# A change to a kernel

A Trainium2 kernel in Tile for eight cores. Each change is traced through the code before it is run; then its result is given, and at the end why.

## The inputs

From the reference program:

~~~python
kernel_name = 'mk_adj_ffn_d1_adj_r2_994187'
~~~

The reference program's inputs, by name, type and shape, before any split over the cores:

~~~text
x: bfloat16 [8192, 128]
adj: bfloat16 [8192, 8192]
L0_gnn_W: bfloat16 [128, 128]
L0_ffn_ln1_w: bfloat16 [128]
L0_ffn_ln2_w: bfloat16 [128]
L0_ffn_wq: bfloat16 [128, 128]
L0_ffn_wk: bfloat16 [64, 128]
L0_ffn_wv: bfloat16 [64, 128]
L0_ffn_wo: bfloat16 [128, 128]
L0_ffn_router_w: bfloat16 [8, 128]
L0_ffn_w1: bfloat16 [8, 341, 128]
L0_ffn_w2: bfloat16 [8, 128, 341]
L0_ffn_w3: bfloat16 [8, 341, 128]
~~~

## The kernel

This version passes the check below.

~~~python
from contextlib import ExitStack
import ml_dtypes
import numpy as np
import concourse.bass as bass
from concourse import mybir
F32 = mybir.dt.float32
F16 = mybir.dt.float16
BF16 = mybir.dt.bfloat16
F8 = mybir.dt.float8e4
ACTF = mybir.ActivationFunctionType
ALU = mybir.AluOpType
AXX = mybir.AxisListType.X
NT, NC, NB = 8192, 8, 8
HID, NE = 341, 8
HF = HID * NE
NK = 22
PAIRS = [(t, e) for e in range(NE) for t in range(NK) if max(128 * t, HID * e) < min(128 * t + 128, HID * e + HID)]
NP = len(PAIRS)
SPLIT = [t for t in range(NK) if 128 * t // HID != min(128 * t + 127, HF - 1) // HID]
assert NP == NK + len(SPLIT)
WHERE = {(t, e): NK + SPLIT.index(t) if t in SPLIT and e > 128 * t // HID else t for t, e in PAIRS}
N_AT = 16
def input_shard_spec():
    return {}
def _tables():
    inv = 1.0 / 10000.0 ** (np.arange(0, 32, 2, dtype=np.float32) / 32)
    fr = np.outer(np.arange(NT, dtype=np.float32), inv)
    emb = np.concatenate([fr, fr], axis=-1).astype(np.float32)
    rope = np.zeros((NC, 128, NB, 2, 128), np.float32)
    for c in range(NC):
        for j, f in enumerate((np.cos, np.sin)):
            rope[c, :, :, j] = np.tile(f(emb[c::8]).T, (4, 1)).reshape(128, NB, 128)
    mask = np.zeros((NC, 128, 2, 2, 2, 32), np.float32)
    k = np.arange(128)
    key = 8 * (k % 16) + k // 16
    for c in range(NC):
        m = (key[:, None] <= 8 * np.arange(16)[None] + c).astype(np.float32)
        mask[c, :, :, 0, :, :16] = m[:, None, None]
        mask[c, :, :, 0, :, 16:] = 1.0
        mask[c, :, :, 1, :, 16:] = m[:, None, None]
    r, cc = np.arange(128)[:, None], np.arange(NC)[:, None, None]
    t, k = np.divmod(np.arange(1024), 128)
    ktok = 8 * (16 * t + k % 16) + k // 16
    neg = np.where(ktok[None, None] <= 8 * r[None] + cc, 0.0, -1e30).astype(ml_dtypes.bfloat16)
    cst = np.zeros((128, NP + 2), np.float32)
    for n, (t, e) in enumerate(PAIRS):
        h = 128 * t + np.arange(128)
        cst[:, n] = (h >= HID * e) & (h < HID * e + HID)
    dup = (np.arange(128) // 32) % 2
    cst[:, NP] = dup
    cst[:, NP + 1] = 1.0 - 2.0 * dup
    return rope.reshape(NC, 128, NB * 256), mask.reshape(NC, 128, 256).astype(ml_dtypes.bfloat16), cst, neg
def _gnn_order():
    t_in = [4.3 + 1.59 * (n + 1) for n in range(4 * NB)]
    s_ok = [1e9] * NB
    free, slot, ready, left = list(range(N_AT)), {}, {}, {}
    todo = [(i, b) for i in range(NB) for b in range(NB)]
    order, t, n = [], 4.3, 0
    while n < 4 * NB or todo:
        if n < 4 * NB and t_in[n] <= t and free:
            i, q = divmod(n, 4)
            slot[i, q] = free.pop(0)
            t += 1.1
            ready[i, q] = t + 1.4
            left[i, q] = 2
            if q == 3:
                s_ok[i] = t + (7.0 if i < NB - 1 else 4.0)
            order.append(("T", i, q))
            n += 1
            continue
        for i, b in todo:
            if ready.get((i, b // 2), 1e9) <= t and s_ok[b] <= t:
                todo.remove((i, b))
                t += 0.55
                order.append(("P", i, b))
                left[i, b // 2] -= 1
                if not left[i, b // 2]:
                    free.append(slot[i, b // 2])
                break
        else:
            t += 0.05
    return order, slot
def kernel(tc, ins, outs):
    nc = tc.nc
    out = outs[0]
    rope_np, mask_np, cst_np, neg_np = _tables()
    rope_d = nc.inline_tensor(rope_np, name="rope_tab")
    mask_d = nc.inline_tensor(mask_np, name="mask_tab")
    cst_d = nc.inline_tensor(cst_np, name="cst_tab")
    neg_d = nc.inline_tensor(neg_np, name="neg_tab")
    id_d = nc.inline_tensor(np.eye(128, dtype=np.float32), name="eye_tab")
    pid = nc.sync.partition_id()
    x_src = ins["x"][:, :].rearrange("(a p c) d -> c p a d", c=NC, p=128)[bass.ds(pid, 1)].rearrange("o p a d -> (o p) a d")
    a_src = ins["adj"][:, :].rearrange("(a p c) j -> c a p j", c=NC, p=128)[bass.ds(pid, 1)]
    rope_src = rope_d[:, :, :][bass.ds(pid, 1)].rearrange("o p (a f) -> (o p) a f", a=NB)
    out_v = out[:, :].rearrange("(a p c) d -> a p c d", p=128, c=NC)
    es = ExitStack()
    with es:
        sb = es.enter_context(tc.sbuf_pool(name="sb", bufs=1))
        wk = wk0 = es.enter_context(tc.sbuf_pool(name="wk", bufs=2))
        ps = es.enter_context(tc.psum_pool(name="ps", bufs=1))
        def ps_s(shape, dt=F32, name="s"):
            return ps.tile(shape, dt, name=name, tag="s", bufs=2)
        def ps_m(shape, dt=F32, name="m"):
            return ps.tile(shape, dt, name=name, tag="m", bufs=1)
        x_bf = sb.tile([128, NB, 128], BF16, name="x_bf")
        nc.sync.dma_start(out=x_bf[:], in_=x_src)
        idf = sb.tile([128, 128], F32, name="idf")
        nc.scalar.dma_start(out=idf[:], in_=id_d[:, :])
        wg_n = sb.tile([128, 128], BF16, name="wg_n")
        nc.scalar.dma_start(out=wg_n[:], in_=ins["L0_gnn_W"][:, :])
        cst = sb.tile([128, NP + 2], F32, name="cst")
        nc.scalar.dma_start(out=cst[:], in_=cst_d[:, :])
        wq_n = sb.tile([128, 128], BF16, name="wq_n")
        nc.scalar.dma_start(out=wq_n[:], in_=ins["L0_ffn_wq"][:, :])
        wkv_n = sb.tile([128, 128], BF16, name="wkv_n")
        nc.scalar.dma_start(out=wkv_n[0:64, :], in_=ins["L0_ffn_wk"][:, :])
        nc.scalar.dma_start(out=wkv_n[64:128, :], in_=ins["L0_ffn_wv"][:, :])
        wo_n = sb.tile([128, 128], BF16, name="wo_n")
        nc.scalar.dma_start(out=wo_n[:], in_=ins["L0_ffn_wo"][:, :])
        rw_n = sb.tile([8, 128], BF16, name="rw_n")
        nc.scalar.dma_start(out=rw_n[:], in_=ins["L0_ffn_router_w"][:, :])
        ln_n = sb.tile([128, 2], BF16, name="ln_n")
        nc.scalar.dma_start(out=ln_n[:, 0:1], in_=ins["L0_ffn_ln1_w"].rearrange("(c o) -> c o", o=1))
        nc.scalar.dma_start(out=ln_n[:, 1:2], in_=ins["L0_ffn_ln2_w"].rearrange("(c o) -> c o", o=1))
        mask = sb.tile([128, 8, 32], BF16, name="mask")
        idb = sb.tile([128, 128], BF16, name="idb")
        nc.vector.tensor_copy(idb[:], idf[:])
        idh = sb.tile([128, 128], F16, name="idh")
        nc.vector.tensor_copy(idh[:], idf[:])
        mhalf = sb.tile([128, 8], F32, name="mhalf")
        nc.gpsimd.memset(mhalf[:], -0.5)
        late = {"e": sb.tile([128, 9], F32, name="ebase")}
        nc.gpsimd.memset(late["e"][:, 0:8], float(np.e))
        nc.gpsimd.memset(late["e"][:, 8:9], -1.0)
        def powm(o, i, n):
            nc.gpsimd.tensor_tensor(o, i, mhalf[:, :n], ALU.pow)
        S_all = [sb.tile([128, NC, 128], F16, name=f"S{a}") for a in range(NB)]
        S_own = [sb.tile([128, 128], F16, name=f"So{a}") for a in range(NB)]
        KV = [sb.tile([128, NC, 192], F16, name=f"KV{a}") for a in range(NB)]
        KV_own = [sb.tile([128, 192], F16, name=f"KVo{a}") for a in range(NB)]
        Kp = [sb.tile([128, 8, 128], F16, name=f"Kp{a}") for a in range(NB)]
        QT = sb.tile([128, NB, 2, 128], F16, name="QT")
        V = [sb.tile([128, 8, 2, 33], F16, name=f"V{a}") for a in range(NB)]
        for a in range(NB):
            nc.gpsimd.memset(V[a][:, :, :, 32:33], 1.0)
        dinv = sb.tile([128, NB], F32, name="dinv")
        x1 = [sb.tile([128, 128], F32, name=f"x1_{a}") for a in range(NB)]
        mvx = sb.tile([128, NB, 2], F32, name="mvx")
        rrx = sb.tile([128, NB, 2], F32, name="rrx")
        R_all = [t[:].bitcast(BF16) for t in S_all]
        lsave = sb.tile([128, NB, 4], F32, name="lsave")
        fine = sb.tile([128, NB + 1], F32, name="fine")
        zero = sb.tile([128, 128], F16, name="zero")
        nc.gpsimd.memset(zero[:], 0.0)
        onef = sb.tile([128, 128], F32, name="onef")
        nc.gpsimd.memset(onef[:], 1.0)
        flag_own = sb.tile([128, 4], F32, name="flag_own")
        flag_all = sb.tile([128, NC, 4], F32, name="flag_all")
        diagP = []
        for t in range(4):
            P = sb.tile([128, 2, 2, 2, 128], BF16, name=f"dP{t}")
            if t:
                nc.gpsimd.memset(P[:].rearrange("p g s h q -> p (g s h) q")[:, :, 0 : 32 * t], 0.0)
            diagP.append(P)
        shared = [t[:] for t in S_all + KV] + [flag_all[:]]
        cc = es.enter_context(tc.collective(replica_groups=[list(range(NC))], shared_outs=shared, sems=4 * NB + 1))
        def allgather(dst, src, slot):
            inc = cc.remote_dma_broadcast_einops(dst, src, remote_sem=cc.sems[slot], repeat="R p f -> S p R f")
            cc.wait_inc(cc.sems[slot], inc, acquire=[dst])
        acc = [ps.tile([128, 4, 128], F32, name=f"acc{i}", tag=f"acc{i}", bufs=1) for i in range(2)]
        acc_started = [False, False]
        def acc_mm(i, lhsT, rhs):
            t = acc[i % 2]
            nc.tensor.matmul(t[:, i // 2, :], lhsT, rhs, start=not acc_started[i % 2], stop=True, skip_group_check=True)
            acc_started[i % 2] = True
        gnn = ExitStack()
        anp = gnn.enter_context(tc.sbuf_pool(name="anp", bufs=3))
        atp = gnn.enter_context(tc.sbuf_pool(name="atp", bufs=1))
        s32 = atp.tile([128, NB, 128], F32, name="s32")
        AT_slots = [atp.tile([128, 2, NC, 128], BF16, name=f"at{i}") for i in range(N_AT)]
        order, slot = _gnn_order()
        WgT = sb.tile([128, 128], BF16, name="WgT")
        pw = ps_m([128, 128], BF16)
        nc.tensor.transpose(pw[:], wg_n[:], idb[:])
        nc.vector.tensor_copy(WgT[:], pw[:])
        mv0 = sb.tile([128, NB, 2], F32, name="mv0")
        for a in range(NB):
            st = wk.tile([128, 6], F32, name="st")
            nc.vector.bn_stats(st[:], x_bf[:, a, :])
            nc.vector.bn_aggr(mv0[:, a, :], st[:])
        ve0 = sb.tile([128, NB], F32, name="ve0")
        nc.vector.tensor_scalar(ve0[:], mv0[:, :, 1], 1e-5, None, ALU.add)
        r0 = sb.tile([128, NB], F32, name="r0")
        powm(r0[:], ve0[:], NB)
        def support(a):
            ln = wk.tile([128, 128], F16, name="ln")
            nc.vector.tensor_scalar(ln[:], x_bf[:, a, :], mv0[:, a, 0:1], r0[:, a : a + 1], ALU.subtract, ALU.mult)
            yield "m"
            pt = ps_m([128, 128], F16)
            nc.tensor.transpose(pt[:], ln[:], idh[:])
            lnT = wk.tile([128, 128], F16, name="lnT")
            nc.vector.tensor_copy(lnT[:], pt[:])
            yield "m"
            pp = ps_m([128, 128])
            nc.tensor.matmul(pp[:], lnT[:], WgT[:], start=True, stop=True)
            nc.vector.tensor_copy(s32[:, a, :], pp[:])
        rs = {}
        def transposes(a, q):
            if q == 0:
                rs[a] = wk.tile([128, 4], F32, name="rs")
            An = anp.tile([128, 2048], BF16, name="An")
            nc.sync.dma_start(out=An[:], in_=a_src[:, a].rearrange("o p j -> (o p) j")[:, q * 2048 : q * 2048 + 2048])
            if q < 3:
                junk = wk.tile([128, 2048], BF16, name="junk", bufs=1)
                nc.scalar.activation(junk[:], An[:], ACTF.Copy, accum_out=rs[a][:, q : q + 1])
            else:
                junk = wk.tile([128, 1024], BF16, name="junk8", bufs=1)
                nc.vector.scalar_tensor_tensor(junk[:], An[:, 0:1024], 1.0, An[:, 1024:2048], ALU.mult, ALU.add, accum_out=rs[a][:, q : q + 1])
            pt = ps_s([128, 2, NC, 128], BF16)
            Av = An[:].rearrange("p (b l c) -> p b c l", b=2, c=NC)
            for b2 in range(2):
                for c in range(NC):
                    nc.tensor.transpose(pt[:, b2, c, :], Av[:, b2, c, :], idb[:])
            at = AT_slots[slot[a, q]]
            nc.vector.tensor_copy(at[:].rearrange("p b c i -> p (b c i)"), pt[:].rearrange("p b c i -> p (b c i)"))
        def degrees(a):
            r3 = wk.tile([128, 1], F32, name="r3")
            nc.vector.tensor_reduce(r3[:], rs[a][:], AXX, ALU.add)
            deg = wk.tile([128, 1], F32, name="deg")
            nc.vector.tensor_scalar(deg[:], r3[:], 1.0, None, ALU.add)
            powm(dinv[:, a : a + 1], deg[:], 1)
        def send_support(a):
            nc.vector.tensor_scalar(S_own[a][:], s32[:, a, :], dinv[:, a : a + 1], None, ALU.mult)
            allgather(S_all[a][:], S_own[a][:], a)
        def product(i, b):
            if b == i:
                acc_mm(i, idh[:], S_own[i][:])
            at = AT_slots[slot[i, b // 2]]
            for c in range(NC):
                acc_mm(i, at[:, b % 2, c, :], S_all[b][:, c, :])
        lnw = sb.tile([128, 2], F32, name="lnw")
        Wn = sb.tile([128, 3, 128], BF16, name="Wn")
        Wr = sb.tile([128, 3, 128], BF16, name="Wr")
        WvT = sb.tile([128, 64], BF16, name="WvT")
        WoT = sb.tile([128, 128], BF16, name="WoT")
        RwT = sb.tile([128, 8], F32, name="RwT")
        def att_weights():
            nc.sync.dma_start(out=mask[:], in_=mask_d[:, :, :][bass.ds(pid, 1)].rearrange("o p l -> (o p) l"))
            nc.vector.tensor_copy(lnw[:], ln_n[:])
            def rot_weights(m, src):
                for u in range(2):
                    wn = Wn[:, m, :].rearrange("c (g u f d) -> c g u f d", g=2, u=2, f=2)[:, :, u]
                    wr = Wr[:, m, :].rearrange("c (g u f d) -> c g u f d", g=2, u=2, f=2)[:, :, u]
                    nc.vector.tensor_copy(wn, src)
                    nc.vector.tensor_scalar(wr[:, :, 0, :], src[:, :, 1, :], -1.0, None, ALU.mult)
                    nc.vector.tensor_copy(wr[:, :, 1, :], src[:, :, 0, :])
            yield "m"
            pt = ps_m([128, 128], BF16)
            nc.tensor.transpose(pt[:], wq_n[:], idb[:])
            qn = wk.tile([128, 128], BF16, name="qn", bufs=1)
            nc.vector.tensor_copy(qn[:], pt[:])
            yield "x"
            qv = qn[:].rearrange("c (g h f d) -> c h g f d", g=2, h=2, f=2)
            for h2 in range(2):
                rot_weights(h2, qv[:, h2])
                yield "m"
            pt = ps_m([128, 128], BF16)
            nc.tensor.transpose(pt[:], wkv_n[:], idb[:])
            qn = wk.tile([128, 128], BF16, name="qn", bufs=1)
            nc.vector.tensor_copy(qn[:], pt[:])
            yield "x"
            rot_weights(2, qn[:, 0:64].rearrange("c (g f d) -> c g f d", g=2, f=2))
            nc.vector.tensor_copy(WvT[:], qn[:, 64:128])
            yield "m"
            pt = ps_m([128, 128], BF16)
            nc.tensor.transpose(pt[:], wo_n[:], idb[:])
            nc.vector.tensor_copy(WoT[:], pt[:])
            yield "m"
            pt = ps_m([128, 8], BF16)
            nc.tensor.transpose(pt[:], rw_n[:], idb[0:8, 0:8])
            nc.vector.tensor_copy(RwT[:], pt[:])
        spare = {"n": 0, "tags": ["m"]}
        def bank(shape, dt=F32):
            spare["n"] += 1
            tag = spare["tags"][spare["n"] % len(spare["tags"])]
            return ps.tile(shape, dt, name="bk", tag=tag, bufs=1)
        def head(a):
            t1 = wk.tile([128, 128], F32, name="t1", bufs=1)
            nc.scalar.activation(t1[:], acc[a % 2][:, a // 2, :], ACTF.Relu, scale=dinv[:, a : a + 1])
            nc.vector.tensor_tensor(x1[a][:], t1[:], x_bf[:, a, :], ALU.add)
            st = wk.tile([128, 6], F32, name="st")
            nc.vector.bn_stats(st[:], x1[a][:])
            nc.vector.bn_aggr(mvx[:, a, :], st[:])
            v2 = wk.tile([128, 2], F32, name="v2")
            nc.gpsimd.tensor_scalar(v2[:, 0:1], mvx[:, a, 1:2], 1.0 + 1e-6, 1e-11, ALU.mult, ALU.add)
            nc.gpsimd.tensor_scalar(v2[:, 1:2], mvx[:, a, 1:2], 1e-5, None, ALU.add)
            powm(rrx[:, a, :], v2[:], 2)
        def tail(a):
            first = a == 0
            early = "twk" not in late
            wk = wk0 if early else late["twk"]
            rp = wk.tile([128, 2, 128], F32, name="rp", bufs=2 if early else 3)
            nc.sync.dma_start(out=rp[:].rearrange("p t l -> p (t l)"), in_=rope_src[:, a])
            hn = wk.tile([128, 128], F32, name="hn", bufs=2 if early else 3)
            nc.vector.tensor_scalar(hn[:], x1[a][:], mvx[:, a, 0:1], rrx[:, a, 0:1], ALU.subtract, ALU.mult)
            yield "m"
            pt = bank([128, 128])
            nc.tensor.transpose(pt[:], hn[:], idf[:])
            hT = wk.tile([128, 2, 128], BF16, name="hT", bufs=2 if early else 3)
            nc.scalar.activation(hT[:, 0, :], pt[:], ACTF.Copy, scale=lnw[:, 0:1])
            nc.vector.scalar_tensor_tensor(hT[:, 1, :], pt[:], lnw[:, 0:1], hT[:, 0, :], ALU.mult, ALU.subtract)
            yield "m"
            pn = ps_s([128, 512])[:] if first else bank([128, 512])[:]
            pn = pn[:, 0:384].rearrange("p (m l) -> p m l", m=3)
            for m in (2, 0, 1):
                for u in range(2):
                    nc.tensor.matmul(pn[:, m, :], Wn[:, m, :], hT[:, u, :], start=(u == 0), stop=(u == 1))
            ta = wk.tile([128, 3, 128], F32, name="ta", bufs=2 if early else 3)
            cosb = rp[:, 0:1, :]
            if first:
                nc.vector.tensor_tensor(ta[:, 2, :], pn[:, 2, :], rp[:, 0, :], ALU.mult)
            else:
                nc.vector.tensor_tensor(ta[:], pn, cosb.to_broadcast([128, 3, 128]), ALU.mult)
            if not first:
                yield "m"
            pr = ps_s([128, 512])[:] if first else bank([128, 512])[:]
            prv = pr[:, 0:384].rearrange("p (m l) -> p m l", m=3)
            for m in (2, 0, 1):
                for u in range(2):
                    nc.tensor.matmul(prv[:, m, :], Wr[:, m, :], hT[:, u, :], start=(u == 0), stop=(u == 1))
            for hf in range(2):
                for u in range(2):
                    nc.tensor.matmul(pr[64 * hf : 64 * hf + 64, 384:448], WvT[:], hT[:, u, 64 * hf : 64 * hf + 64], start=(u == 0), stop=(u == 1))
            tb = wk.tile([128, 3, 128], F32, name="tb", bufs=2 if early else 3)
            nc.vector.tensor_tensor(tb[:, 2, :], prv[:, 2, :], rp[:, 1, :], ALU.mult)
            ks = wk.tile([128, 128], F32, name="ks", bufs=2 if early else 3)
            nc.vector.tensor_tensor(ks[:], ta[:, 2, :], tb[:, 2, :], ALU.add)
            nc.scalar.copy(KV_own[a][:, 128:192], pr[:, 384:448])
            k16 = wk.tile([128, 128], F16, name="k16", bufs=2 if early else 3)
            nc.vector.tensor_scalar(k16[:], ks[:], cst[:, NP + 1 : NP + 2], None, ALU.mult)
            nc.vector.scalar_tensor_tensor(KV_own[a][:, 0:128], ks[:], cst[:, NP : NP + 1], k16[:], ALU.mult, ALU.add)
            allgather(KV[a][:], KV_own[a][:], NB + a)
            if first:
                nc.vector.tensor_tensor(ta[:, 0:2, :], pn[:, 0:2, :], cosb.to_broadcast([128, 2, 128]), ALU.mult)
            nc.vector.tensor_tensor(tb[:, 0:2, :], prv[:, 0:2, :], rp[:, 1:2, :].to_broadcast([128, 2, 128]), ALU.mult)
            nc.vector.tensor_tensor(QT[:, a], ta[:, 0:2, :], tb[:, 0:2, :], ALU.add)
            for _ in range(1 if first else 3):
                yield "w"
            yield "x"
            nc.vector.tensor_copy(Kp[a][:].rearrange("p s (c r) -> p s c r", c=NC), KV[a][:, :, 0:128].rearrange("p c (s r) -> p s c r", r=16))
            vt = wk.tile([128, 4, 128], F16, name="vt", bufs=2 if early else 3)
            nc.vector.tensor_copy(vt[:].rearrange("p s (c r) -> p s c r", c=NC), KV[a][:, :, 128:192].rearrange("p c (s r) -> p s c r", r=16))
            vts[a] = vt
        vts = {}
        def vtail(a):
            vt = vts[a]
            yield "m"
            pv = bank([128, 4, 128], F16)
            for t in range(4):
                nc.tensor.transpose(pv[:, t, :], vt[:, t, :], idh[:])
            for h in range(2):
                (nc.scalar.copy if a < 3 else nc.vector.tensor_copy)(V[a][:, 4 * h : 4 * h + 4, :, 0:32], pv[:, :, 64 * h : 64 * h + 64].rearrange("p t (g d) -> p t g d", g=2))
        def open_pools():
            late["moe"] = es.enter_context(tc.sbuf_pool(name="moe", bufs=1, reuse_waits="tile"))
            late["twk"] = es.enter_context(tc.sbuf_pool(name="twk", bufs=1, reuse_waits="tile"))
            late["mwk"] = es.enter_context(tc.sbuf_pool(name="mwk", bufs=2, reuse_waits="tile"))
        def moe_weights():
            moe, mwk = late["moe"], late["mwk"]
            wn = []
            for n in ("L0_ffn_w1", "L0_ffn_w3"):
                w = moe.tile([128, NK, 128], BF16, name=n[-2:] + "n")
                nc.vector.memset(w[32:64, NK - 1, :], 0.0)
                nc.vector.memset(w[64:128, NK - 1, :], 0.0)
                src = ins[n][:, :, :].rearrange("e h c -> (e h) c")
                nc.sync.dma_start(out=w[:, 0 : NK - 1, :], in_=src[0 : 128 * (NK - 1)].rearrange("(t p) c -> p t c", p=128))
                nc.sync.dma_start(out=w[0 : HF - 128 * (NK - 1), NK - 1, :], in_=src[128 * (NK - 1) :])
                wn.append(w)
            w2n = moe.tile([128, NK * 128], BF16, name="w2n")
            nc.vector.memset(w2n[:, HF:], 0.0)
            nc.sync.dma_start(out=w2n[:, 0:HF].rearrange("c (e h) -> c e h", e=NE), in_=ins["L0_ffn_w2"][:, :, :].rearrange("e c h -> c e h"))
            late["W1T"] = W1T = moe.tile([128, NK, 128], BF16, name="W1T")
            late["W3T"] = W3T = moe.tile([128, NK, 128], BF16, name="W3T")
            late["W2T"] = W2T = moe.tile([128, NP, 128], BF16, name="W2T")
            late["R_own"] = [moe.tile([128, 128], BF16, name=f"Ro{a}") for a in range(NB)]
            for _ in range(6):
                yield "w"
            yield "m"
            for w, WT in zip(wn, (W1T, W3T)):
                for t0 in range(0, NK, 4):
                    n = min(4, NK - t0)
                    pt = bank([128, 4, 128], BF16)
                    for t in range(n):
                        nc.tensor.transpose(pt[:, t, :], w[:, t0 + t, :], idb[:])
                    nc.vector.tensor_copy(WT[:, t0 : t0 + n, :], pt[:, 0:n, :])
                    yield "m"
            for t0 in range(0, NK, 4):
                n = min(4, NK - t0)
                pt = bank([128, 4, 128], BF16)
                for j in range(n):
                    nc.tensor.transpose(pt[:, j, :], w2n[:, 128 * (t0 + j) : 128 * (t0 + j) + 128], idb[:])
                nc.vector.tensor_copy(W2T[:, t0 : t0 + n, :], pt[:, 0:n, :])
                for t in range(t0, t0 + n):
                    if t in SPLIT:
                        j = NK + SPLIT.index(t)
                        k = PAIRS.index((t, 128 * t // HID))
                        nc.gpsimd.tensor_scalar(W2T[:, j, :], W2T[:, t, :], cst[:, k + 1 : k + 2], None, ALU.mult)
                        nc.gpsimd.tensor_scalar(W2T[:, t, :], W2T[:, t, :], cst[:, k : k + 1], None, ALU.mult)
                yield "m"
        fronts = {}
        def front(a):
            mwk, yb = late["mwk"], ybs[a]
            pt = ps_m([128, 128], F16)
            nc.tensor.transpose(pt[:], yb[:].rearrange("p h d -> p (h d)"), idh[:])
            yT = mwk.tile([128, 128], F16, name="yT")
            nc.vector.tensor_copy(yT[:], pt[:])
            yr = mwk.tile([128, 128], F32, name="yr")
            nc.vector.tensor_scalar(yr[:], x1[a][:], mvx[:, a, 0:1], rrx[:, a, 1:2], ALU.subtract, ALU.mult)
            yield "m"
            po = ps_m([128, 128])
            nc.tensor.matmul(po[:], yT[:], WoT[:], start=True, stop=True)
            xa = mwk.tile([128, 128], F32, name="xa")
            nc.vector.tensor_tensor(xa[:], po[:], yr[:], ALU.add)
            sq = mwk.tile([128, 128], F32, name="sq")
            ss = mwk.tile([128, 1], F32, name="ss")
            nc.vector.scalar_tensor_tensor(sq[:], xa[:], 1.0, xa[:], ALU.mult, ALU.mult, accum_out=ss[:])
            ms = mwk.tile([128, 1], F32, name="ms")
            nc.vector.tensor_scalar(ms[:], ss[:], 1.0 / 128, 1e-6, ALU.mult, ALU.add)
            rf = mwk.tile([128, 1], F32, name="rf")
            powm(rf[:], ms[:], 1)
            yield "w"
            yield "x"
            base = mwk.tile([128, 128], F32, name="base")
            nc.gpsimd.tensor_tensor(base[:], xa[:], x1[a][:], ALU.add)
            fl = mwk.tile([128, 128], F32, name="fl")
            nc.vector.tensor_scalar(fl[:], xa[:], rf[:], None, ALU.mult)
            yield "w"
            yield "m"
            pf = ps_m([128, 128])
            nc.tensor.transpose(pf[:], fl[:], idf[:])
            fT = mwk.tile([128, 128], F32, name="fT")
            nc.vector.tensor_scalar(fT[:], pf[:], lnw[:, 1:2], None, ALU.mult)
            fTb = mwk.tile([128, 128], F16, name="fTb")
            nc.gpsimd.tensor_copy(fTb[:], fT[:])
            yield "w"
            yield "m"
            pr = ps_m([128, 8])
            nc.tensor.matmul(pr[:], fT[:], RwT[:], start=True, stop=True)
            lg = mwk.tile([128, 8], F32, name="lg")
            nc.vector.tensor_copy(lg[:], pr[:])
            m8 = mwk.tile([128, 8], F32, name="m8")
            nc.vector.max(m8[:], lg[:])
            nm = mwk.tile([128, 1], F32, name="nm")
            nc.gpsimd.tensor_scalar(nm[:], m8[:, 0:1], -1.0, None, ALU.mult)
            yield "w"
            yield "x"
            ex = mwk.tile([128, 8], F32, name="ex")
            Z = mwk.tile([128, 1], F32, name="Z")
            nc.scalar.activation(ex[:], lg[:], ACTF.Exp, bias=nm[:], accum_out=Z[:])
            em = mwk.tile([128, 8], F32, name="em")
            s2_ = mwk.tile([128, 1], F32, name="s2_")
            nc.vector.scalar_tensor_tensor(em[:], lg[:], m8[:, 1:2], ex[:], ALU.is_ge, ALU.mult, accum_out=s2_[:])
            den = mwk.tile([128, 1], F32, name="den")
            nc.gpsimd.tensor_scalar(den[:], Z[:], 1e-9, s2_[:], ALU.mult, ALU.add)
            gt = mwk.tile([128, 8], F32, name="gt")
            rd = mwk.tile([128, 1], F32, name="rd")
            nc.gpsimd.tensor_tensor(rd[:], den[:], late["e"][:, 8:9], ALU.pow)
            nc.gpsimd.tensor_scalar(gt[:], em[:], rd[:], 0.5, ALU.mult, ALU.mult)
            fronts[a] = fTb, gt, base
        hhs, groups = {}, {}
        def up(a):
            mwk, W1T, W3T = (late[n] for n in ("mwk", "W1T", "W3T"))
            fTb = fronts[a][0]
            hhs[a] = hh = [mwk.tile([128, 2, 128], BF16, name="hh", bufs=NK) for _ in range(NK // 2)]
            groups[a] = 0
            for n in range(NK // 2):
                h = ps.tile([128, 4, 128], F32, name="h13", tag=f"acc{n % 2}", bufs=1)
                for j in range(2):
                    nc.tensor.matmul(h[:, j, :], W1T[:, 2 * n + j, :], fTb[:], start=True, stop=True)
                for j in range(2):
                    nc.tensor.matmul(h[:, 2 + j, :], W3T[:, 2 * n + j, :], fTb[:], start=True, stop=True)
                yield "A"
                th = mwk.tile([128, 2, 128], F32, name="th")
                nc.scalar.activation(th[:], h[:, 0:2], ACTF.Tanh, scale=0.5)
                qq = mwk.tile([128, 2, 128], F32, name="qq")
                nc.vector.scalar_tensor_tensor(qq[:], th[:], 1.0, h[:, 0:2], ALU.add, ALU.mult)
                nc.vector.tensor_tensor(hh[n][:], qq[:], h[:, 2:4], ALU.mult)
                groups[a] = n + 1
                if n < NK // 2 - 1:
                    yield "B"
        def need(e):
            return min(HID * e + HID - 1, HF - 1) // 256 + 1
        def down(a, send=None):
            mwk, W2T, R_own = (late[n] for n in ("mwk", "W2T", "R_own"))
            fTb, gt, prev = fronts[a]
            for e in range(NE):
                pm = ps_m([128, 128], name="pm")
                mine = [k for k in range(NP) if PAIRS[k][1] == e]
                for k in mine:
                    t = PAIRS[k][0]
                    nc.tensor.matmul(pm[:], hhs[a][t // 2][:, t % 2, :], W2T[:, WHERE[PAIRS[k]], :], start=(k == mine[0]), stop=(k == mine[-1]))
                yield "G"
                nxt = R_own[a] if e == NE - 1 else mwk.tile([128, 128], F32, name="mo")
                nc.vector.scalar_tensor_tensor(nxt[:], pm[:], gt[:, e : e + 1], prev[:], ALU.mult, ALU.add)
                prev = nxt
                if e < NE - 1:
                    yield e + 1
            dst, slot = send(a) if send else (R_all[a], 2 * NB + a)
            allgather(dst, R_own[a][:], slot)
            nc.sync.dma_start(out=out_v[a], in_=dst)
        def last_tile(a, fill, rest, check):
            mwk, W1T, W3T, W2T, R_own = (late[n] for n in ("mwk", "W1T", "W3T", "W2T", "R_own"))
            yb = ybs[a]
            wm = ps_s([128, 2, 512])
            def warm(n):
                for _ in range(n):
                    nc.tensor.matmul(wm[:, 0, 0:128], idb[:], idb[:], start=True, stop=True)
            pt = ps_m([128, 128], F16)
            nc.tensor.transpose(pt[:], yb[:].rearrange("p h d -> p (h d)"), idh[:])
            rest[0]()
            warm(5)
            yT = mwk.tile([128, 128], F16, name="yT")
            nc.vector.tensor_copy(yT[:], pt[:])
            po = ps_m([128, 128])
            nc.tensor.matmul(po[:], yT[:], WoT[:], start=True, stop=True)
            warm(5)
            rest[1]()
            xa = mwk.tile([128, 128], F32, name="xa")
            nc.vector.tensor_tensor(xa[:], po[:], late["yr"][:], ALU.add)
            sq = mwk.tile([128, 128], F32, name="sq")
            ss = mwk.tile([128, 1], F32, name="ss")
            nc.vector.scalar_tensor_tensor(sq[:], xa[:], 1.0, xa[:], ALU.mult, ALU.mult, accum_out=ss[:])
            ms = mwk.tile([128, 1], F32, name="ms")
            nc.vector.tensor_scalar(ms[:], ss[:], 1.0 / 128, 1e-6, ALU.mult, ALU.add)
            rf = mwk.tile([128, 1], F32, name="rf")
            powm(rf[:], ms[:], 1)
            fill(1)
            warm(6)
            next(check)
            fl = mwk.tile([128, 128], F32, name="fl")
            nc.vector.tensor_scalar(fl[:], xa[:], rf[:], None, ALU.mult)
            base = mwk.tile([128, 128], F32, name="base")
            nc.gpsimd.tensor_tensor(base[:], xa[:], x1[a][:], ALU.add)
            pf = ps_m([128, 128])
            nc.tensor.transpose(pf[:], fl[:], idf[:])
            warm(4)
            fTb = mwk.tile([128, 128], F16, name="fTb")
            nc.vector.tensor_scalar(fTb[:], pf[:], lnw[:, 1:2], None, ALU.mult)
            fT = mwk.tile([128, 128], F32, name="fT")
            nc.vector.tensor_scalar(fT[:], pf[:], lnw[:, 1:2], None, ALU.mult)
            def gates():
                pr = ps_m([128, 8])
                nc.tensor.matmul(pr[:], fT[:], RwT[:], start=True, stop=True)
                lg = mwk.tile([128, 8], F32, name="lg")
                nc.vector.tensor_copy(lg[:], pr[:])
                m8 = mwk.tile([128, 8], F32, name="m8")
                nc.vector.max(m8[:], lg[:])
                yield
                fill(1)
                df = mwk.tile([128, 8], F32, name="df")
                nc.vector.tensor_scalar(df[:], lg[:], m8[:, 0:1], None, ALU.subtract)
                ex = mwk.tile([128, 8], F32, name="ex")
                nc.gpsimd.tensor_tensor(ex[:], late["e"][:, 0:8], df[:], ALU.pow)
                yield
                em = mwk.tile([128, 8], F32, name="em")
                s2_ = mwk.tile([128, 1], F32, name="s2_")
                Z = mwk.tile([128, 1], F32, name="Z")
                nc.vector.tensor_reduce(Z[:], ex[:], AXX, ALU.add)
                nc.vector.scalar_tensor_tensor(em[:], lg[:], m8[:, 1:2], ex[:], ALU.is_ge, ALU.mult, accum_out=s2_[:])
                yield
                den = mwk.tile([128, 1], F32, name="den")
                nc.vector.scalar_tensor_tensor(den[:], Z[:], 1e-9, s2_[:], ALU.mult, ALU.add)
                rd = mwk.tile([128, 1], F32, name="rd")
                nc.vector.reciprocal(rd[:], den[:])
                gt = mwk.tile([128, 8], F32, name="gt")
                nc.vector.tensor_scalar(gt[:], em[:], rd[:], None, ALU.mult)
                late["gt"] = gt
            G = gates()
            hhs = []
            banks = {}
            state = {"k": 0, "prev": None, "mo": 0, "acc": base}
            where = (("o", "m", "acc0", "acc1", "s"), (0, 0, 1, 1, 2, 2, 3, 4))
            def bank_of(e):
                b = where[1][e]
                if b not in banks:
                    tag = where[0][b]
                    banks[b] = ps_s([128, 8, 128])[:, 0:4] if tag == "s" else ps.tile([128, 4, 128], F32, name="pm", tag=tag, bufs=1)[:]
                return banks[b][:, e % 2, :]
            def down(avail):
                while state["k"] < NP and PAIRS[state["k"]][0] < avail:
                    t, e = PAIRS[state["k"]]
                    first = state["k"] == 0 or PAIRS[state["k"] - 1][1] != e
                    end = state["k"] == NP - 1 or PAIRS[state["k"] + 1][1] != e
                    if e == 7 and first:
                        gate(1)
                    nc.tensor.matmul(bank_of(e), hhs[t // 4][:, t % 4, :], W2T[:, WHERE[t, e], :], start=first, stop=end)
                    state["k"] += 1
            def gate(upto):
                while state["mo"] <= upto:
                    e = state["mo"]
                    nxt = mwk.tile([128, 128], F32, name=f"mo{e % 2}")
                    if e % 2 == 0:
                        nc.scalar.activation(nxt[:], bank_of(e), ACTF.Copy, scale=late["gt"][:, e : e + 1])
                        if e > 1:
                            nc.vector.tensor_tensor(state["acc"][:], state["prev"][:], state["acc"][:], ALU.add)
                    else:
                        nc.vector.scalar_tensor_tensor(nxt[:], bank_of(e), late["gt"][:, e : e + 1], state["prev"][:], ALU.mult, ALU.add)
                        if e == NE - 1:
                            nc.vector.tensor_tensor(R_own[a][:], nxt[:], state["acc"][:], ALU.add)
                    state["prev"] = nxt
                    state["mo"] += 1
            for g, t0 in enumerate(range(0, NK, 4)):
                n = min(4, NK - t0)
                h = ps_s([128, 2, 4, 128], name="hl")
                for u, W in enumerate((W1T, W3T)):
                    for j in range(n):
                        nc.tensor.matmul(h[:, u, j, :], W[:, t0 + j, :], fTb[:], start=True, stop=True)
                if g == 0:
                    next(G)
                if g == 1:
                    next(check)
                if g >= 2:
                    down(4 * (g - 1))
                sl = wk.tile([128, 2, 2, 2, 128], BF16, name="P", bufs=3)
                sl = sl[:].rearrange("p g s h q -> p (g s h q)").bitcast(F32).rearrange("p (t q) -> p t q", t=4)
                nc.scalar.activation(sl[:, 0:n, :], h[:, 0, 0:n, :], ACTF.Silu)
                hh = diagP[g // 2][:, g % 2].rearrange("p s h q -> p (s h) q")
                nc.vector.tensor_tensor(hh[:, 0:n, :], sl[:, 0:n, :], h[:, 1, 0:n, :], ALU.mult)
                hhs.append(hh)
                if g == 0:
                    next(G)
                if g == 2:
                    fill(100)
                if g == 3:
                    next(G)
                    next(G, None)
                    gate(1)
                if g == 4:
                    gate(2)
            down(NK)
            next(check, None)
            gate(NE - 1)
            allgather(R_all[a], R_own[a][:], 2 * NB + a)
            nc.sync.dma_start(out=out_v[a], in_=R_all[a])
        def check_rows():
            lf = lsave[:].rearrange("p a h -> p (a h)")
            lo = wk.tile([128, 4 * NB], F32, name="lo", bufs=1)
            nc.vector.tensor_scalar(lo[:], lf, 1e-30, None, ALU.is_ge)
            hi = wk.tile([128, 4 * NB], F32, name="hi", bufs=1)
            nc.vector.scalar_tensor_tensor(hi[:], lf, 1e36, lo[:], ALU.is_le, ALU.mult, accum_out=fine[:, NB : NB + 1])
            nf = wk.tile([128, 1], F32, name="nf", bufs=1)
            nc.vector.tensor_reduce(nf[:], fine[:], AXX, ALU.add)
            bad = wk.tile([128, 1], F32, name="bad", bufs=1)
            nc.vector.tensor_scalar(bad[:], nf[:], 128.0 * NB + 4 * NB - 0.5, None, ALU.is_lt)
            yield "m"
            pb = ps_m([128, 1])
            nc.tensor.matmul(pb[:], onef[:], bad[:], start=True, stop=True)
            nc.vector.tensor_copy(flag_own[:], pb[:].to_broadcast([128, 4]))
            allgather(flag_all[:], flag_own[:], 3 * NB)
            yield "x"
            fs = wk.tile([1, 1], F32, name="fs", bufs=1)
            nc.vector.tensor_reduce(fs[:], flag_all[0:1, :, 0], AXX, ALU.add)
            late["flag"] = fi = sb.tile([1, 1], mybir.dt.int32, name="fi")
            nc.vector.tensor_copy(fi[:], fs[:])
        def with_maximum():
            flat = [t[:].rearrange("p g s h q -> p (g s h q)") for t in diagP]
            neg = flat[0]
            nc.sync.dma_start(out=neg, in_=neg_d[:, :, :][bass.ds(pid, 1)].rearrange("o p l -> (o p) l"))
            def rows(a, g, h2, kg):
                sc = ps_s([128, 512])
                gs = slice(64 * g, 64 * g + 64)
                nc.tensor.matmul(sc[:], QT[gs, a, h2, :], Kp[kg // 2][gs, 4 * (kg % 2) : 4 * (kg % 2) + 4, :], start=True, stop=True)
                if kg < 2 * a:
                    return sc[:]
                sm = flat[1].bitcast(F32)
                nc.vector.tensor_tensor(sm, sc[:], neg[:, 512 * (kg - 2 * a) : 512 * (kg - 2 * a) + 512], ALU.add)
                return sm
            for a in range(NB):
                n = 2 * a + 2
                gm = wk.tile([128, 4, 16], F32, name="gm", bufs=1)
                for g in range(2):
                    for h2 in range(2):
                        for kg in range(n):
                            nc.vector.tensor_reduce(gm[:, 2 * g + h2, kg : kg + 1], rows(a, g, h2, kg), AXX, ALU.max)
                mx = wk.tile([128, 4], F32, name="mx", bufs=1)
                nc.vector.tensor_reduce(mx[:], gm[:, :, 0:n], AXX, ALU.max)
                nm = wk.tile([128, 4], F32, name="nmx", bufs=1)
                nc.vector.tensor_scalar(nm[:], mx[:], -SC, None, ALU.mult)
                O = ps.tile([128, 4, 33], F32, name="O", tag="o", bufs=1)
                for g in range(2):
                    for h2 in range(2):
                        for kg in range(n):
                            h = 2 * g + h2
                            P = wk.tile([128, 2, 2, 2, 128], BF16, name="P", bufs=3)
                            P = P[:].rearrange("p g s h q -> p (g s h q)")
                            nc.scalar.activation(P[:, 0:512], rows(a, g, h2, kg), ACTF.Exp, scale=SC, bias=nm[:, h : h + 1])
                            pt = ps_m([128, 4, 128], BF16)
                            for t in range(4):
                                nc.tensor.transpose(pt[:, t, :], P[:, 128 * t : 128 * t + 128], idb[:])
                            PT = flat[2 + kg % 2][:, 0:512].rearrange("p (t q) -> p t q", t=4)
                            nc.vector.tensor_copy(PT, pt[:])
                            for t in range(4):
                                nc.tensor.matmul(O[:, h, :], PT[:, t, :], V[kg // 2][:, 4 * (kg % 2) + t, g, :], start=(h == 0 and kg == 0 and t == 0), stop=True, skip_group_check=True)
                rl = wk.tile([128, 4], F32, name="rl")
                nc.vector.reciprocal(rl[:], O[:, :, 32])
                yb = wk.tile([128, 4, 32], F16, name="yb", bufs=NB)
                nc.vector.tensor_tensor(yb[:], O[:, :, 0:32], rl[:].rearrange("p (h o) -> p h o", o=1).to_broadcast([128, 4, 32]), ALU.mult)
                ybs[a] = yb
                for _ in front(a):
                    pass
                again = lambda a: (KV[a][:].rearrange("p c f -> p (c f)")[:, 0:1024].rearrange("p (c f) -> p c f", c=NC).bitcast(BF16), 3 * NB + 1 + a)
                for _ in up(a):
                    pass
                for _ in down(a, again):
                    pass
        SC = float(32.0**-0.5)
        def scores(a, s0):
            diag = s0 >= 8 * a
            q0 = 16 * (s0 - 8 * a) if diag else 0
            sc = ps_s([128, 2, 2, 2, 128])
            for s2 in range(2):
                s = s0 + s2
                for g in range(2):
                    gs = slice(64 * g, 64 * g + 64)
                    nc.tensor.matmul(sc[:, g, s2, :, q0:], Kp[s // 8][gs, s % 8, :], QT[gs, a, :, q0:], start=True, stop=True)
            P = diagP[q0 // 32] if diag else wk.tile([128, 2, 2, 2, 128], BF16, name="P", bufs=3)
            Pf = P[:].rearrange("p g s h q -> p (g s h) q")
            nc.scalar.activation(Pf[:, :, q0:], sc[:].rearrange("p g s h q -> p (g s h) q")[:, :, q0:], ACTF.Exp, scale=SC)
            return P
        def causal(s0, a, P):
            if s0 >= 8 * a:
                q0 = 16 * (s0 - 8 * a)
                Pf = P[:].rearrange("p g s h q -> p (g s h) q")
                nc.vector.tensor_tensor(Pf[:, :, q0 : q0 + 32], Pf[:, :, q0 : q0 + 32], mask[:], ALU.mult)
        ybs = {}
        cur = {}
        def values(a, s0, P):
            while ("vtail", s0 // 8) not in ended:
                run(("vtail",))
            if s0 == 0:
                cur["O"] = ps.tile([128, 4, 33], F32, name="O", tag="o", bufs=1)
            O = cur["O"]
            for s2 in range(2):
                s = s0 + s2
                for g in range(2):
                    for h2 in range(2):
                        nc.tensor.matmul(
                            O[:, 2 * g + h2, :], P[:, g, s2, h2, :], V[s // 8][:, s % 8, g, :],
                            start=(s == 0 and g == 0 and h2 == 0), stop=True, skip_group_check=True,
                        )
            if s0 == 8 * a + 6:
                finish.append((a, O))
        finish = []
        def normalise(defer=None):
            while finish:
                a, O = finish.pop()
                rl = wk.tile([128, 4], F32, name="rl")
                nc.vector.reciprocal(rl[:], O[:, :, 32])
                if defer is None:
                    nc.vector.tensor_copy(lsave[:, a, :], O[:, :, 32])
                yb = wk.tile([128, 4, 32], F16, name="yb", bufs=NB)
                nc.vector.tensor_tensor(yb[:], O[:, :, 0:32], rl[:].rearrange("p (h o) -> p h o", o=1).to_broadcast([128, 4, 32]), ALU.mult)
                ybs[a] = yb
                if defer is not None:
                    defer.append(lambda: nc.vector.tensor_copy(lsave[:, a, :], O[:, :, 32]))
                    continue
                ok = wk.tile([128, 128], F16, name="ok", bufs=1)
                nc.vector.scalar_tensor_tensor(ok[:], yb[:].rearrange("p h d -> p (h d)"), 0.0, zero[:], ALU.mult, ALU.is_equal, accum_out=fine[:, a : a + 1])
        ended, started, gens = set(), set(), []
        pos = 0
        left = {i: NB for i in range(NB)}
        def start(kind, i, make):
            if (kind, i) not in started:
                started.add((kind, i))
                gens.append([kind, i, make(), {"up": "B", "down": 0}.get(kind, "x")])
        def run(kinds, m=1):
            for it in [it for it in gens if it[0] in kinds and it not in hold]:
                if it[3] == "m":
                    if not m:
                        continue
                    m -= 1
                if it[0] == "up" and it[3] != m:
                    continue
                if it[0] == "down" and (it[3] == "G") != (m == "G"):
                    continue
                if it[0] == "down" and m != "G" and (it[1] not in ready_groups or ready_groups[it[1]] < need(it[3]) or busy):
                    continue
                if it[0] == "down":
                    busy.append(1)
                try:
                    it[3] = next(it[2])
                except StopIteration:
                    gens.remove(it)
                    ended.add((it[0], it[1]))
            return m
        ready_groups, busy, hold = {}, [], []
        late_steps = []
        def gnn_step():
            nonlocal pos
            if pos == len(order):
                return False
            k, i, j = order[pos]
            pos += 1
            if k == "P":
                product(i, j)
                left[i] -= 1
                if not left[i]:
                    head(i)
                return True
            transposes(i, j)
            for a in range(NB):
                if a < 2 or ("sup", a - 2) in ended:
                    start("sup", a, lambda: support(a))
            if ("sup", NB - 1) in ended:
                start("attw", 0, att_weights)
            run(("sup", "attw"))
            todo, late_steps[:] = list(late_steps), []
            for f in todo:
                f()
            if j == 3:
                degrees(i)
                if i == NB - 1:
                    send_support(i)
                else:
                    late_steps.append(lambda: send_support(i))
            return True
        def start_tails():
            for a in range(NB):
                n = 3 if "twk" in late else 2
                if not left[a] and (a < n or ("tail", a - n) in ended):
                    start("tail", a, lambda: tail(a))
                if ("tail", a) in ended:
                    start("vtail", a, lambda: vtail(a))
        def tails():
            return all(("vtail", i) in ended for i in range(NB))
        def posts():
            if pos < len(order):
                return
            if ("w", 0) not in started:
                gnn.close()
                open_pools()
                spare["tags"] = ["m", "acc0", "acc1"]
                start("w", 0, moe_weights)
            if not tails():
                return
            ready = ("w", 0) in ended
            if ready:
                spare["tags"] = ["m"]
            for a in range(NB):
                if a in ybs and a < NB - 1 and (a == 0 or ("front", a - 1) in ended) and (a < 2 or ("down", a - 2) in ended):
                    start("front", a, lambda: front(a))
                if ready and ("front", a) in ended and (a == 0 or ("up", a - 1) in ended):
                    start("up", a, lambda: up(a))
                if ("up", a) in started and (a == 0 or ("down", a - 1) in ended):
                    start("down", a, lambda: down(a))
        manual = ExitStack()
        manual.enter_context(tc.manual_schedule(engines={mybir.EngineType.PE, mybir.EngineType.Activation, mybir.EngineType.DVE, mybir.EngineType.Pool, mybir.EngineType.SP}))
        def side():
            start_tails()
            m = run(("vtail",), len(spare["tags"]))
            far = [it for it in gens if it[0] == "tail" and it[1] > cur_a[0] + 1]
            hold[:] = far[1:]
            m = run(("tail",), m)
            hold[:] = []
            return run(("w",), run(("front", "check"), m))
        cur_a = [NB]
        while ("tail", 0) not in ended:
            gnn_step()
            if not left[0]:
                gnn_step()
            posts()
            side()
        quanta = [(a, s0) for a in range(NB) for s0 in range(0, 8 * a + 8, 2)]
        pend = []
        for a, s0 in quanta:
            while ("tail", a) not in ended:
                gnn_step()
                posts()
                side()
            cur_a[0] = a
            if pend:
                causal(*pend[-1])
            ready_groups.update(groups)
            busy.clear()
            run(("down",), "G")
            run(("up",), "A")
            P = scores(a, s0)
            posts()
            if len(pend) == 2:
                s_, a_, P_ = pend.pop(0)
                values(a_, s_, P_)
                normalise()
            pend.append((s0, a, P))
            spare_m = side()
            gnn_step()
            run(("up",), "B")
            busy.clear()
            if spare_m:
                run(("down",), "D")
        causal(*pend[-1])
        sl0 = wk.tile([128, 1], F32, name="sl0", bufs=1)
        nc.scalar.activation(sl0[:], mhalf[:, 0:1], ACTF.Silu)
        late["yr"] = yr = late["mwk"].tile([128, 128], F32, name="yr")
        nc.vector.tensor_scalar(yr[:], x1[NB - 1][:], mvx[:, NB - 1, 0:1], rrx[:, NB - 1, 1:2], ALU.subtract, ALU.mult)
        for s_, a_, P_ in pend:
            values(a_, s_, P_)
        rest = []
        normalise(rest)
        def fine7():
            ok = wk.tile([128, 128], F16, name="ok", bufs=1)
            nc.vector.scalar_tensor_tensor(ok[:], ybs[NB - 1][:].rearrange("p h d -> p (h d)"), 0.0, zero[:], ALU.mult, ALU.is_equal, accum_out=fine[:, NB - 1 : NB])
        def fill(n):
            for _ in range(n):
                if ("down", NB - 2) in ended:
                    break
                ready_groups.update(groups)
                busy.clear()
                run(("down",), "G")
                run(("front",), 1)
                run(("up",), "A")
                busy.clear()
                run(("down",), "D")
                busy.clear()
                run(("down",), "G")
                posts()
                run(("up",), "B")
        last_tile(NB - 1, fill, rest + [fine7], check_rows())
        manual.close()
        anybad = nc.values_load(late["flag"][0:1, 0:1], min_val=0, max_val=1024)
        with tc.If(anybad > 0):
            with_maximum()
~~~

## The check

Each version is built for the chip and then run in the instruction-level simulator with its race detector on. The run must end, and the outputs must be finite and agree with the reference within bounds. A version can fail by a data race, a semaphore race, a deadlock, NaN or inf, wrong values, a read of memory that it has not written, or a refusal by the build. The simulator fills memory that was never written with NaN and refuses most reads of bytes that still belong to an earlier tile. Tile gives a tile its slot at its first write; tiles of one tag take their slots in the order in which the code first writes them, while other ready work may be reordered; a deadlock over slots is found when the kernel is built.

## Change 1, to the kernel above

~~~diff
--- before.py
+++ after.py
@@ -345,7 +345,7 @@
                 nc.vector.tensor_tensor(ta[:, 0:2, :], pn[:, 0:2, :], cosb.to_broadcast([128, 2, 128]), ALU.mult)
             nc.vector.tensor_tensor(tb[:, 0:2, :], prv[:, 0:2, :], rp[:, 1:2, :].to_broadcast([128, 2, 128]), ALU.mult)
             nc.vector.tensor_tensor(QT[:, a], ta[:, 0:2, :], tb[:, 0:2, :], ALU.add)
-            for _ in range(1 if first else 3):
+            for _ in range((1, 3)[a] if a < 2 else 6):
                 yield "w"
             yield "x"
             nc.vector.tensor_copy(Kp[a][:].rearrange("p s (c r) -> p s c r", c=NC), KV[a][:, :, 0:128].rearrange("p c (s r) -> p s c r", r=16))
@@ -841,8 +841,6 @@
                 open_pools()
                 spare["tags"] = ["m", "acc0", "acc1"]
                 start("w", 0, moe_weights)
-            if not tails():
-                return
             ready = ("w", 0) in ended
             if ready:
                 spare["tags"] = ["m"]
@@ -924,6 +922,8 @@
                 run(("down",), "G")
                 posts()
                 run(("up",), "B")
+        busy.clear()
+        run(("down",), "G")
         last_tile(NB - 1, fill, rest + [fine7], check_rows())
         manual.close()
         anybad = nc.values_load(late["flag"][0:1, 0:1], min_val=0, max_val=1024)
~~~

### Trace

1. Hunk by hunk.
 - In `tail`, the number of `"w"` yields between `allgather(KV...)` and the `Kp` copy goes from 1/3 to 1, 3, then 6 for a >= 2. It touches `KV[a]`, `vt` and pool `twk`.
 - In `posts`, `if not tails(): return` goes. `front`/`up`/`down` may now run beside later tails. Tags `m`, `acc0`, `acc1`, pool `mwk` and the `R_all` slots are affected.
 - Before `last_tile`, `busy.clear()` and `run(("down",), "G")` are added. They touch tag `m`.

2. Yields. For a >= 2, `tail` needs eleven calls: to m, m, m, w1, five more w, x, end. Each tail has one `rp`, `hn`, `hT`, `ta`, `tb`, `ks`, `k16`. At most three are in flight on 3 buffers, or two on 2 while `early`. `vt(a)` reuses the slot of `vt(a-2)` while `early` and of `vt(a-3)` in `twk`, and `side` runs `vtail` ahead of `tail`, with one m step for it. No slot wait points forward.

3. When do the gates open? `_gnn_order` has 32 T and 64 P entries. Sixteen slots bound the P left after the last T to 32, and about seven P fit in the 4.0 before `s_ok[7]`. Roughly 23 or fewer remain after (0,7). The first loop takes two per trip for about five trips, so `pos == len(order)` falls near quantum 14 or before. `moe_weights` then needs 1 + 6 + 1 + 18, about 26, calls, so `ready` comes near quantum 40.

4. Does `up` meet a bank tile on `acc0`/`acc1`? `ready` sets `spare["tags"] = ["m"]` before `start("up", ...)` in the same `posts`. Each `bank` tile of `tail`, `vtail` and `moe_weights` is read in the step that allocates it; `pn` is read into `ta` before its yield. So after that, up to `last_tile`, the `acc` tags have only `up`, and its `h` is read before the next `h` of that tag.

5. Does anything take `m` while `pm` of `down` sits at `"G"`? Stage D is last in a quantum, and the next one runs `run(("down",), "G")` before `scores`, `values` and `side`. The gap is `while ("tail", a) not in ended`, which comes before the G run. A tail's transpose there would wait for `pm`, whose DVE read is behind that tail's own DVE copy: a slot cycle. It needs a late tail after `down` has started.

6. Count for step 5. Tile a starts at quantum 0, 4, 12, 24, 40, 60, 84, 112. `down(0)` cannot start before `ready`, near 40, so only a = 5, 6, 7 matter. `hold[:] = far[1:]` still leaves the first far tail moving. At eleven calls each, tail 2 ends by about 12, tail 3 about 16, tail 4 about 26, tail 5 about 37, tail 6 about 48, tail 7 about 60. Needed are 60, 84 and 112. A shared m budget of 1 after `ready` costs a few quanta. The loop is not entered with `pm` open.

7. Remote writes: `R_all` is a bitcast of `S_all`, and `tails()` used to imply that every peer had finished reading `S_all`. Can R(0) now land too early? `down(0)` ends past quantum 50. Its DVE write of `R_own[0]` follows, on the same engine, the `Kp[4]` copy that waited for KV(4) from every core. A peer's KV(4) comes from projection matmuls placed behind the end of its GNN products: until `twk` opens at their end, tail 4 needs tail 2 ended. The Trainium skill's TensorE page says MATMULs complete in program order, so those `S_all` reads are over. Slots `2 * NB + a` stay distinct.

8. Depth of `mwk`. `front(a)` still waits for `down(a - 2)`, so `fTb`, `gt`, `base` have two live owners; `hh` has 22 buffers for two ups of 11. `ybs` has 8. `twk` and `mwk` allocations interleave in the code, as `moe` and `twk` already do, with the same tags and sizes; no growth.

9. SP queue: the `out_v[0]` store may now precede a tail's `rope_src` load and waits for peers' R(0). No peer's R(0) depends on anything after that store, since all run one program order. No cycle.

10. Third hunk. If the last quantum leaves `pm` at G, `scalar_tensor_tensor` reads it before `ps_m` in `last_tile`; if that was e = 7, the send follows normally. If not at G, the call does nothing. `fill` then either continues or breaks on `("down", 6)`; it leaves no `pm` open. `acc0`/`acc1` are first used by `last_tile` at g = 3, after `fill(100)`. `yr` has two buffers: the late one and `front(6)`'s.

11. Forecast: a pass. The riskiest new access is the remote write of R(0) into `S_all[0]`, closed by the KV(4) wait before the `Kp` copy; the `pm` slot cycle is closed by the tail counts of step 6, which rest on an estimated schedule.

Verdict before the run: it passes the check (chance of passing: 80 in 100).

### Result

The version passed the check.

## Why change 1 passed

A near version deadlocked:

~~~text
concourse.bass_interp.DeadlockException: Deadlock detected!
Tile m_6008 (needed by I-6009, InstMatmult from kernel.py::519) is waiting for a slot of tag 'm' (without tag= or offset=, a tile's tag is its name) of pool 'ps' (bufs=1); all of that tag's slots are held by pm_5977.
If the tiles on a line above must be live at the same time, raise bufs= for their tag or give some of them another tag.
Core 0, ins I-6011, InstMatmult from kernel.py::517 deadlocked waiting for instruction I-6009, InstMatmult from kernel.py::519 to start in instruction I-6011
[cut]
~~~

From that version to this one:

~~~diff
--- before.py
+++ after.py
@@ -842,6 +842,4 @@
                 spare["tags"] = ["m", "acc0", "acc1"]
                 start("w", 0, moe_weights)
-            if not tails():
-                return
             ready = ("w", 0) in ended
             if ready:
@@ -925,4 +923,6 @@
                 posts()
                 run(("up",), "B")
+        busy.clear()
+        run(("down",), "G")
         last_tile(NB - 1, fill, rest + [fine7], check_rows())
         manual.close()
~~~

The weak place is the entry to `last_tile`. `down` yields `"G"` between the matmuls into `pm` and the `scalar_tensor_tensor` that reads it. Tag `m` has `bufs=1`, so a later `ps_m` must wait for that read. A quantum can end with `run(("down",), "D")`, which leaves `pm` open, and `last_tile` takes `ps_m` for its transpose before its first `fill(1)`. Under `tc.manual_schedule` the engines keep the written order.

The near version shows this cycle. `m_6008` waits for the slot held by `pm_5977`, and I-6011 waits for I-6009. Counted from the line numbers of the first hunk, source line 517 is the matmul in `warm` and line 519 is the transpose after it. The read of `pm` would be issued only by the later `fill`, behind work that needs the transpose.

The passing version would issue that read first with `busy.clear()` and `run(("down",), "G")`, if a `pm` were still open there. Removing `if not tails(): return` also lets `down` start earlier and shifts where it stands at the end. No run with only one of these two edits is shown. The near version is the kernel with the first hunk alone, so the new yields were enough to bring the fault out. The kernel before the change had no flush: likely its schedule ended with no `pm` open, though no printed count shows it.

The rule comes from the code and the message: under a `tc.manual_schedule` whose `engines=` lists the last reader's engine, a one-slot tile's last reader must not be written, on its engine, behind work that needs the next tile of its tag.

On a chip. No chip run of this version is shown, and a pass in the simulator leaves that open.

The trace in hindsight. The forecast was right. Step 10 covers the fault: the new `run(("down",), "G")` would issue the read of an open `pm` before `last_tile` takes tag `m`. It left open whether `pm` is ever open there; the near run shows it was in that version. Step 5 is incomplete where it calls the `while` loop "The gap": the exit into `last_tile` is a second one, and the near version failed there. Step 11 does not list it among the risks.

Step 10 also has a false number: "first used by `last_tile` at g = 3". Expert 4 starts at row 1364, t = 10, so `acc0` is first used by `down(12)` at g = 4; expert 6 starts at row 2046, t = 15, so `acc1` at g = 5. Both remain after `fill(100)`.

Steps 3 and 6 estimate the quanta, and step 7 leans on them. The pass settles for the simulator the doubts about the tail gap and the early R(0) write, not the estimated counts.

To carry over. When a change shifts the pacing of generators that yield between a PSUM tile's matmuls and its read, check every exit of the pacing loop, the last one included, for an open tile whose one-slot tag the following code takes before that read is issued.
